# A change to a kernel

A Trainium2 kernel in raw Bass. Each change is traced through the code before it is run; then its result is given, and at the end why.

## The inputs

The reference program's inputs, by name, type and shape:

~~~text
L0_attn_hidden_states: float32 [4, 1024, 128]
L0_attn_W_in: float32 [512, 128]
L0_attn_W_out: float32 [128, 256]
L0_attn_conv_w_fwd: float32 [256, 4]
L0_attn_conv_b_fwd: float32 [256]
L0_attn_Wx_fwd: float32 [96, 256]
L0_attn_Wdt_fwd: float32 [256, 64]
L0_attn_bdt_fwd: float32 [256]
L0_attn_A_log_fwd: float32 [256, 16]
L0_attn_D_fwd: float32 [256]
L0_attn_conv_w_rev: float32 [256, 4]
L0_attn_conv_b_rev: float32 [256]
L0_attn_Wx_rev: float32 [96, 256]
L0_attn_Wdt_rev: float32 [256, 64]
L0_attn_bdt_rev: float32 [256]
L0_attn_A_log_rev: float32 [256, 16]
L0_attn_D_rev: float32 [256]
L0_ffn_weight: float32 [128, 128]
L0_ffn_ln_gamma: float32 [128]
L0_ffn_ln_beta: float32 [128]
~~~

## The kernel

This version passes the check below. Parts that the changes do not touch are left out, as marked.

~~~python
import concourse.bass as bass
from concourse import mybir
from contextlib import ExitStack
BATCH, SEQ, MODEL = 4, 1024, 128
INNER, STATES, TAPS, RANK = 256, 16, 4, 64
P = 128
DT = INNER // P
CHUNK = 512
CHUNKS = SEQ // CHUNK
TT = CHUNK // P
TILES = BATCH * SEQ // P
FWD, REV = 0, 1
# ... lines 13 to 24 stand in the diff
ADDED_AT = ((), (), ()) + ((0,), (1, 2)) + tuple((n - 2,) for n in range(5, STATES))
EXPS_AHEAD = 1
B_AHEAD = 3
DA_BANKS = 3
# ... lines 29 to 40 left out
def build(nc, h, w_in, w_out, conv_w_f, conv_b_f, wx_f, wdt_f, bdt_f, alog_f, d_f,
# ... lines 42 to 49 left out
    with ExitStack() as ctx:
        def sb(name, shape, dt=f32):
            return ctx.enter_context(nc.sbuf_tensor(name, shape, dt))
        def pb(name, shape):
            return ctx.enter_context(nc.psum_tensor(name, shape, f32))
        def sem(name):
# ... lines 56 to 67 stand in the diff
        d_col = sb("d_col", [P, 2, DT])
        neg_a = sb("neg_a", [P, 2, DT, STATES])
        gamma_col = sb("gamma_col", [P, 1])
        beta_col = sb("beta_col", [P, 1])
        w_raw = sb("w_raw", [P, P])
# ... lines 73 to 81 stand in the diff
        dtx = sb("dtx", [P, 2, DT, CHUNK])
        bc_parts = sb("bc_parts", [P, 2, CHUNK], bf16)
        x_dbl = sb("x_dbl", [P, CHUNK])
# ... lines 85 to 108 left out
        x1 = sb("x1", [P, TILES, P])
        xn_t = sb("xn_t", [P, TILES * P])
        part_max = sb("part_max", [P, TILES // TT])
        half = sb("half", [P, TILES])
        tiny = sb("tiny", [P, 16])
        w_in_raw = ch[:, 0, :, :].rearrange("p a t -> p (a t)")[:, 0:4 * P].rearrange("p (q m) -> p q m", q=4)
        w_out_raw = ch[:, 1, 0, 0:INNER]
# ... lines 116 to 123 left out
        y_ps = pb("y_ps", [P, DT, CHUNK])
        da_ps = pb("da_ps", [P, DA_BANKS, CHUNK])
# ... lines 126 to 133 stand in the diff
         rstd1_ready, bias1_ready, x1_ready, x1_kept, mv2_ready, rstd2_ready, bias2_ready, xn_ready, xn_ps, xn_sb, max_ready, all_max,
# ... lines 135 to 142 stand in the diff
             "rstd1_ready bias1_ready x1_ready x1_kept mv2_ready rstd2_ready bias2_ready xn_ready xn_ps xn_sb max_ready all_max "
             "w_sum w_sum_all wq_ready bias_last_ready clipped out_ps z_ready mv_last_ready "
# ... lines 145 to 148 left out
        def following(b, s):
            return (b, s + 1) if s + 1 < NG else (b + 1, 0)
        def prepares(prepare, b, s, n, last):
            nxt = following(b, s)
            if not (last and s == NG - 1):
                for stage, step in LATER_STAGES.items():
                    if step == n:
                        prepare(*nxt, stage)
            if not (last and s >= NG - 2):
                for stage, step in FIRST_STAGES.items():
                    if step == n:
                        prepare(*following(*nxt), stage)
# ... lines 161 to 172 left out
            return slice(c * CHUNK, (c + 1) * CHUNK)
        def in_scan_order(ap, s):
# ... lines 175 to 182 stand in the diff
        def last_column(s):
            return CHUNK - 1 if GROUPS[s][0] == FWD else 0
        @block.sync
        def _(sp):
            sp.dma_start(h_in[:], h_tiles[0]).then_inc(h_in_ready, 16)
            sp.dma_start(w_in_raw, w_in.rearrange("(q p) m -> p q m", p=P)).then_inc(w_in_in, 16)
# ... lines 189 to 192 left out
            def load_conv(g, loaded):
                cw, cb = directions[g][:2]
                sp.dma_start(conv_w[:, g], cw.rearrange("(a p) k -> p a k", p=P)).then_inc(loaded, 16)
                per_channel(conv_b[:, g], cb).then_inc(loaded, 16)
# ... lines 197 to 217 left out
            def store_rows(b, s):
                sp.wait_ge(x_dbl_sb, NG * b + s + 1)
                sp.dma_start(bc_rows[s], x_dbl[0:2 * STATES, :]).then_inc(rows_stored, 16)
# ... lines 221 to 231 left out
            def batch(b, first, last):
                for s in range(NG):
                    if s == 0 and not last:
                        sp.wait_ge(ht_ps, CHUNKS * (b + 1))
                        sp.dma_start(h_in[:], tokens_of(b + 1)).then_inc(h_in_ready, 16)
                    if s == 2:
                        if not first:
                            sp.wait_ge(resid_ready, CHUNKS * b)
                        sp.dma_start(h_res[:], tokens_of(b)).then_inc(h_res_ready, 16)
                    load_c(b, s, POOL_C[s][0])
                    for n in range(STATES):
# ... lines 243 to 245 left out
                        if n == ROWS_AT and not (last and s == NG - 1):
                            store_rows(*following(b, s))
# ... lines 248 to 255 left out
        def _(pool):
            nc.gpsimd.memset(ident[:], 0.0).then_inc(ident_zero, 1)
            pool.wait_ge(ident_zero, 1)
# ... lines 259 to 266 stand in the diff
            nc.gpsimd.memset(half[:], -0.5).then_inc(half_ready, 1)
            pool.wait_ge(half_ready, 1)
            def times_b(b, s, n):
# ... lines 270 to 273 left out
                if not (isinstance(group, int) and group == 0 and n < RING):
                    pool.wait_ge(scanned, DT * (STATES * group + n - RING + 1))
                nc.gpsimd.tensor_tensor(dbx[:, n % RING], dtx[:, s % 2],
                                        b_ring[:, n % RING, :].unsqueeze(1).to_broadcast([P, DT, CHUNK]),
                                        ALU.mult).then_inc(dbx_ready, 1)
            def times_c(b, s, n):
# ... lines 280 to 283 left out
                if not (isinstance(group, int) and group == 0 and n < RING):
                    pool.wait_ge(summed, STATES * group + n - RING + 1)
                nc.gpsimd.tensor_tensor(ch[:, n % RING], hs[:, n % RING],
                                        c_ring[:, slot, :].unsqueeze(1).to_broadcast([P, DT, CHUNK]),
                                        ALU.mult).then_inc(ch_pool, 1)
            def inverse_deviation(e, mv, mv_ready, rstd, rstd_ready, eps):
                pool.wait_ge(mv_ready, 2 * (e + 1))
                nc.gpsimd.tensor_tensor(rstd[:], mv[:, :, 1], half[:, 0:TT], ALU.pow).then_inc(rstd_ready, 1)
            def batch(b, first, last):
                for s in range(NG):
                    for n in range(STATES):
                        if first and s == 1 and n == 0:
                            pool.wait_ge(w_sum, 1)
                            nc.gpsimd.partition_all_reduce(tiny[:, 1:2], tiny[:, 0:1], P, REDUCE.add).then_inc(w_sum_all, 1)
# ... lines 298 to 317 left out
            for c in range(BATCH):
                pool.wait_ge(mv_last_ready, 2 * (c + 1))
                t = slice(c * TILES // BATCH, (c + 1) * TILES // BATCH)
                nc.gpsimd.tensor_tensor(rstd_last[:, t], mv_last[:, t, 1], half[:, t],
                                        ALU.pow).then_inc(rstd_last_ready, 1)
        @block.scalar
        def _(act):
            nc.scalar.preload_act_table_set(SILU)
# ... lines 326 to 339 stand in the diff
                    act.wait_ge(g_ready, CHUNKS * b)
                act.wait_ge(z_ps, DT * CHUNKS * b + j + 1)
                nc.scalar.copy(silu_z[:, a, c * CHUNK:(c + 1) * CHUNK], pre[:]).then_inc(z_raw, 1)
            def prepare(b, s, stage):
                q = NG * b + s
# ... lines 345 to 366 stand in the diff
                    if not zero:
                        act.wait_ge(u_ps, 2 * q)
                        act.wait_ge(bc_rest_ready, q)
                        act.wait_ge(rows_stored, 16 * q)
                    nc.scalar.copy(x_dbl[:], pre[:]).then_inc(x_dbl_sb, 1)
                    if not (isinstance(q, int) and q < 2):
                        act.wait_ge(c_ps_ready, vector_c(b, s - 1) if s else vector_c(b - 1, NG - 1))
                    nc.scalar.copy(bc_parts[0:64, par], pre[0:64, :]).then_inc(bc_hi, 1)
                if stage == "middle":
                    act.wait_ge(bc_rest_ready, q + 1)
                    nc.scalar.copy(bc_parts[32:64, par], bc_rest[32:64, :]).then_inc(bc_mid, 1)
                if stage in ("take u0", "take u1"):
                    a = int(stage[-1])
# ... lines 380 to 386 stand in the diff
                    act.wait_ge(u_taken, 4 * (q + 1))
                    nc.scalar.activation(sp_e[:], sp_e[:], ACT.Exp, scale=-1.0).then_inc(sp_e_ready, 1)
                if stage == "square":
                    act.wait_ge(sp_e_ready, q + 1)
                    nc.scalar.activation(sp_s[:], sp_e[:], ACT.Square, bias=minus_three_quarters[:]).then_inc(sp_square, 1)
                if stage == "ln":
                    nc.scalar.activation(sp_l[:], sp_e[:], ACT.Ln, bias=above_one[:]).then_inc(sp_l_ready, 1)
            def silu_of_z(b, c):
                act.wait_ge(z_raw, DT * CHUNKS * (b + 1))
                part = silu_z[:, :, c * CHUNK:(c + 1) * CHUNK]
                nc.scalar.activation(part, part, ACT.Silu).then_inc(silu_z_ready, 1)
            def keep_state(b, s, n):
                act.wait_ge(scanned, DT * (STATES * (NG * b + s) + n + 1))
                nc.scalar.copy(carry[:, :, n:n + 1],
                               hs[:, n % RING, :, last_column(s):last_column(s) + 1]).then_inc(carried, 1)
            def normalise(b_e, h_e):
                e = 2 * b_e + h_e
                act.wait_ge(bias1_ready, e + 1)
                for j in range(TT):
                    nc.scalar.activation(xn[:, j, :], resid[:, j, :], ACT.Identity, scale=rstd1[:, j:j + 1],
                                         bias=bias1[:, j:j + 1]).then_inc(x1_ready, 1)
            def normalise_again(b_e, h_e):
# ... lines 409 to 411 left out
                for j in range(TT):
                    nc.scalar.activation(xn[:, j, :], xn[:, j, :], ACT.Identity, scale=rstd2[:, j:j + 1],
                                         bias=bias2[:, j:j + 1]).then_inc(xn_ready, 1)
            def keep_x1(b_e, h_e):
# ... lines 416 to 419 left out
                nc.scalar.copy(dst, xn[:]).then_inc(x1_kept, 1)
            def norm_out(b_e, h_e):
# ... lines 422 to 425 left out
                nc.scalar.activation(dst, pre[:], ACT.Identity,
                                     scale=gamma_col[:], bias=beta_col[:]).then_inc(xn_sb, 1)
            def batch(b, first, last):
                for s in range(NG):
# ... lines 430 to 433 left out
                    for n in range(STATES):
# ... lines 435 to 437 left out
                        if n == FIRST_STAGES["silu"]:
                            last_half += EXPS_AHEAD
                        if n == FIRST_STAGES["silu"] + 1:
                            first_half += EXPS_AHEAD
                        for half in range(first_half, last_half + 1):
                            state, a = divmod(half, DT)
                            if half >= DA_BANKS:
                                act.wait_ge(scanned, DT * STATES * group + half - DA_BANKS + 1)
                            elif not (first and s == 0):
                                same_bank = max(k for k in range(DT * STATES) if k % DA_BANKS == half)
                                act.wait_ge(scanned, DT * STATES * (group - 1) + same_bank + 1)
                            nc.scalar.activation(da_ps[:, half % DA_BANKS, :], dt[:, s % 2, a, :], ACT.Exp,
                                                 scale=neg_a[:, g, a, state:state + 1]).then_inc(da_ready, 1)
                        if n >= 2 and s in (0, 2):
                            keep_state(b, s, n - 2)
                        elif n < 2 and s in (1, 3):
                            keep_state(b, s - 1, n - 2 + STATES)
# ... lines 455 to 471 stand in the diff
                                normalise(of, h_e)
                            if n == CLOSING["scale2"]:
                                normalise_again(of, h_e)
                            if n == CLOSING["keep"]:
# ... lines 476 to 505 stand in the diff
            act.wait_ge(cols_in, 16 * 5)
            batches(act, batch)
# ... lines 508 to 512 left out
            for c in range(BATCH):
                act.wait_ge(bias_last_ready, c + 1)
                for m in range(per * c, per * (c + 1)):
                    ins = nc.scalar.activation(z_last[:, m, :], z_last[:, m, :], ACT.Identity,
                                               scale=rstd_last[:, m:m + 1], bias=bias_last[:, m:m + 1])
                ins.then_inc(final_ready, 1)
        @block.vector
        def _(dve):
            small = [0]
            def chained(ins):
                small[0] += 1
                ins.then_inc(small_dve, 1)
                dve.wait_ge(small_dve, small[0])
            dve.wait_ge(ident_ready, 1)
            chained(nc.vector.tensor_tensor(xn[:, 0, 0:32], ident[:, 0:32], ident[:, 32:64], ALU.add))
# ... lines 528 to 542 stand in the diff
                nc.vector.tensor_copy(wx_rev_t[:].rearrange("p a m -> p (a m)"), pre[:, 0:DT * P]).then_inc(weights_sb, 1)
            def constants():
                dve.wait_ge(a_exp, 1)
                nc.vector.tensor_scalar(neg_a[:], neg_a[:], -1.0, None, ALU.mult).then_inc(a_ready, 1)
                for g in range(2):
                    for a in range(DT):
                        nc.vector.tensor_scalar(diag_d[:, g, a, :], ident[:], d_col[:, g, a:a + 1], None,
                                                ALU.mult).then_inc(diag_ready, 1)
            def quantise_weight():
                dve.wait_ge(w_sum_all, 1)
                chained(nc.vector.tensor_scalar(tiny[:, 2:3], tiny[:, 1:2], 1.0 / (P * P), None, ALU.mult))
                chained(nc.vector.tensor_scalar(tiny[:, 3:4], tiny[:, 2:3], QUANT_EPS, None, ALU.add))
                chained(nc.vector.reciprocal(tiny[:, 3:4], tiny[:, 3:4]))
                chained(nc.vector.tensor_scalar(w_q[:], w_raw[:], tiny[:, 3:4], ROUND, ALU.mult, ALU.add))
                chained(nc.vector.tensor_scalar(w_q[:], w_q[:], ROUND, 1.0, ALU.subtract, ALU.min))
                nc.vector.tensor_scalar(w_q[:], w_q[:], -1.0, None, ALU.max).then_inc(wq_ready, 1)
            def prepare(b, s, stage):
# ... lines 560 to 575 stand in the diff
                    nc.vector.tensor_tensor(bc_rest[:], x_dbl[0:64, :], bc_parts[0:64, par],
                                            ALU.subtract).then_inc(bc_rest_ready, 1)
                if stage == "third":
                    dve.wait_ge(bc_mid, q + 1)
                    nc.vector.tensor_tensor(bc_parts[64:96, par], bc_rest[32:64, :], bc_parts[32:64, par],
                                            ALU.subtract).then_inc(bc_ready, 1)
                if stage == "series":
                    dve.wait_ge(sp_square, q + 1)
                    nc.vector.scalar_tensor_tensor(sp_s[:], sp_s[:], 39.0 / 16.0, sp_e[:],
                                                   ALU.add, ALU.mult).then_inc(sp_cube, 1)
                if stage == "min":
                    dve.wait_ge(sp_cube, q + 1)
                    dve.wait_ge(sp_l_ready, q + 1)
                    nc.vector.scalar_tensor_tensor(sp_s[:], sp_l[:], 3.0, sp_s[:],
                                                   ALU.mult, ALU.min).then_inc(sp_min, 1)
                if stage == "dt":
                    dve.wait_ge(sp_min, q + 1)
                    if not (isinstance(q, int) and q < 2):
                        dve.wait_ge(da_ready, DT * STATES * (q - 1))
                    nc.vector.scalar_tensor_tensor(dt[:, par], sp_s[:], 1.0 / 3.0, sp_r[:],
                                                   ALU.mult, ALU.add).then_inc(dt_ready, 1)
                if stage == "dtx":
                    dve.wait_ge(dt_ready, q + 1)
                    dve.wait_ge(xs_ready, q + 1)
                    if not (isinstance(q, int) and q < 2):
                        dve.wait_ge(dbx_ready, STATES * (q - 1))
                    nc.vector.tensor_tensor(dtx[:, par], dt[:, par], xs[:, par], ALU.mult).then_inc(dtx_ready, 1)
            def times_c(b, s, n):
# ... lines 604 to 608 left out
                nc.vector.tensor_tensor(ch[:, n % RING], hs[:, n % RING],
                                        c_ps[:, vector_c(0, s, n) % C_BANKS, :].unsqueeze(1).to_broadcast([P, DT, CHUNK]),
                                        ALU.mult).then_inc(ch_vector, 1)
# ... lines 612 to 623 left out
            def aggregate(mv, mv_ready):
                for j in range(TT):
                    ins = nc.vector.bn_aggr(mv[:, j, :], stats[:, j, :])
# ... lines 627 to 669 left out
            def batch(b, first, last):
                for s in range(NG):
# ... lines 672 to 674 left out
                    for n in range(STATES):
# ... lines 676 to 681 left out
                        for a in range(DT):
# ... lines 683 to 701 left out
                            nc.vector.tensor_tensor_scan(in_scan_order(hs[:, n % RING, a, :], s),
                                                         in_scan_order(da_ps[:, da_bank(n, a), :], s),
                                                         in_scan_order(dbx[:, n % RING, a, :], s),
                                                         initial, ALU.mult, ALU.add).then_inc(scanned, 1)
# ... lines 706 to 713 left out
                        if not (first and s == 0 and n == 0):
# ... lines 715 to 718 left out
                        if n == CLOSING["gate"] and s == 0 and not first:
# ... lines 720 to 722 left out
                        if s == 0 and not first:
# ... lines 724 to 726 left out
                        if n == CLOSING["largest"] and s == 0 and not first:
                            largest(b - 1, 1)
# ... lines 729 to 747 stand in the diff
            gate(BATCH - 1, 3)
            for n in range(STATES):
# ... lines 750 to 755 left out
            gamma, inverse, scale_in, scale_out, scale, limit, minus_limit = (tiny[:, k:k + 1] for k in range(5, 12))
# ... lines 757 to 759 left out
            nc.vector.tensor_scalar(limit, gamma, (QB - QUANT_EPS) / QB, None, ALU.mult).then_inc(small_dve, 1)
            small[0] += 1
            chained(nc.vector.tensor_scalar(minus_limit, gamma, -(QB - QUANT_EPS) / QB, None, ALU.mult))
# ... lines 763 to 777 left out
            def last_sum(c):
                t0 = c * per
                for i in range(2):
# ... lines 781 to 783 left out
                    nc.vector.scalar_tensor_tensor(z_last[:, t, :].rearrange("p t m -> p (t m)"), last_bank(j),
                                                   scale, x1[:, t, :].rearrange("p t m -> p (t m)"),
                                                   ALU.mult, ALU.add).then_inc(z_ready, 1)
# ... lines 787 to 792 left out
                for m in range(per):
                    ins = nc.vector.bn_aggr(mv_last[:, t0 + m, :], stats_last[:, t0 + m, :])
                ins.then_inc(mv_last_ready, 1)
                dve.wait_ge(mv_last_ready, 2 * c + 1)
                nc.vector.tensor_scalar(mv_last[:, t0:t0 + per, 1], mv_last[:, t0:t0 + per, 1], LN1_EPS, None,
                                        ALU.add).then_inc(mv_last_ready, 1)
            def last_bias(c):
                t = slice(c * per, (c + 1) * per)
                dve.wait_ge(rstd_last_ready, c + 1)
                nc.vector.scalar_tensor_tensor(bias_last[:, t], mv_last[:, t, 0], -1.0, rstd_last[:, t],
                                               ALU.mult, ALU.mult).then_inc(bias_last_ready, 1)
# ... lines 804 to 807 left out
            last_bias(BATCH - 1)
# ... lines 809 to 818 stand in the diff
                pe.wait_ge(raw_zero, 1)
                for a in range(DT):
                    nc.tensor.transpose(y_ps[:, 1, a * P:(a + 1) * P], w_out_raw[:, a * P:(a + 1) * P], ident[:])
                    ins = nc.tensor.transpose(y_ps[:, 1, (2 + a) * P:(3 + a) * P], wx_raw[:, 0, a * P:(a + 1) * P], ident[:])
                ins.then_inc(weights_ps, 1)
                for g in range(2):
                    for a in range(DT):
# ... lines 826 to 832 stand in the diff
            def wx_half(g, a):
                return w_mix_t[:, 2 + a, :] if g == FWD else wx_rev_t[:, a, :]
            def transpose_h(b, c):
                if c == 0:
# ... lines 837 to 883 stand in the diff
                g, c = GROUPS[s]
                pe.wait_ge(xs_ready, NG * b + s + 1)
                if pre_before:
                    pe.wait_ge(*pre_before)
                for a in range(DT):
                    ins = nc.tensor.matmul(pre[:], wx_half(g, a), xs[:, s % 2, a, :], start=a == 0, stop=a == DT - 1)
                ins.then_inc(x_dbl_ps, 1)
            def make_u(b, s, a):
                q = NG * b + s
                bank = pre[:]
                if a == 0:
# ... lines 895 to 901 stand in the diff
            def broadcast_c(b, s, n):
                group, k = NG * b + s, vector_c(0, s, n)
                if n == 0:
                    pe.wait_ge(bc_ready, group + 1)
                if not (isinstance(b, int) and b == 0 and k < C_BANKS):
                    pe.wait_ge(ch_vector, NVC * b + k - C_BANKS + 1)
                nc.tensor.matmul(c_ps[:, k % C_BANKS, :], select[:, n, :], bc_parts[:, s % 2],
                                 start=True, stop=True).then_inc(c_ps_ready, 1)
            def add_state(b, s, n):
                wait_c_product(pe, b, s, n)
                for a in range(DT):
                    ins = nc.tensor.matmul(y_ps[:, a, :], ident[:], ch[:, n % RING, a, :], start=False,
                                           stop=n == STATES - 1 and s != 1)
                ins.then_inc(summed, 1)
            def start_sum(b, s, first):
                g, c = GROUPS[s]
                if s == 0 and first:
                    pe.wait_ge(weights_sb, 2)
                    pe.wait_ge(diag_ready, 4)
                elif s == 0:
                    pe.wait_ge(g_ready, CHUNKS * b)
                elif s == 1:
                    pe.wait_ge(y_saved, b + 1)
                elif s == 3:
                    pe.wait_ge(g_ready, CHUNKS * b + 1)
                for a in range(DT):
                    nc.tensor.matmul(y_ps[:, a, :], diag_d[:, g, a, :], xs[:, s % 2, a, :], start=s != 2, stop=False)
                    if s == 3:
                        nc.tensor.matmul(y_ps[:, a, :], ident[:], y_fwd[:, a, :], start=False, stop=False)
            def output_product(b, h_e, last):
                e = 2 * b + h_e
                pe.wait_ge(g_ready, e + 1)
                if h_e == 0 and last:
                    pe.wait_ge(u_taken, 4 * NG * BATCH)
                elif h_e == 0:
                    pe.wait_ge(u_taken, 4 * (NG * (b + 1) + 1))
                elif last:
                    pe.wait_ge(xn_sb, e)
                else:
                    pe.wait_ge(u_taken, 4 * (NG * (b + 1) + 2))
                for t in range(TT):
                    for a in range(DT):
                        ins = nc.tensor.matmul(pre[:, t * P:(t + 1) * P], gated[:, a, t * P:(t + 1) * P],
                                               w_mix_t[:, a, :], start=a == 0, stop=a == DT - 1)
                ins.then_inc(o_ps, 1)
            def transpose_norm(b, h_e):
                e = 2 * b + h_e
                pe.wait_ge(xn_ready, TT * (e + 1))
# ... lines 950 to 965 stand in the diff
                        if n not in POOL_C[s]:
                            broadcast_c(b, s, n)
                        if not (last and s == NG - 1):
# ... lines 969 to 993 stand in the diff
                            add_state(b, s - 1, n - 2 + STATES)
                        elif n < 2 and not first:
                            add_state(b - 1, NG - 1, n - 2 + STATES)
                        if n == CLOSING["start sum"]:
                            start_sum(b, s, first)
                        for m in ADDED_AT[n]:
# ... lines 1000 to 1021 stand in the diff
            add_state(BATCH - 1, NG - 1, STATES - 1)
# ... lines 1023 to 1026 left out
            for j in range(2 * BATCH):
                pe.wait_ge(clipped, j + 1)
                bank = last_bank(j)
                for t in range(TT):
                    k = (j * TT + t) * P
                    ins = nc.tensor.matmul(bank[:, t * P:(t + 1) * P], xn_t[:, k:k + P], w_q[:], start=True, stop=True)
                ins.then_inc(out_ps, 1)
# ... lines 1034 to 1051 left out
~~~

## The check

Each version is built for the chip and then run in the instruction-level simulator with its race detector on. The run must end, and the outputs must be finite and agree with the reference within bounds. A version can fail by a data race, a semaphore race, a deadlock, NaN or inf, wrong values, a read of memory that it has not written, or a refusal by the build. The simulator fills memory that was never written with NaN and refuses most reads of bytes that still belong to an earlier tile.

## Change 1, to the kernel above

~~~diff
--- before.py
+++ after.py
@@ -13,12 +13,14 @@
 GROUPS = ((FWD, 0), (FWD, 1), (REV, 1), (REV, 0))
 NG = len(GROUPS)
 RING = 4
-FIRST_STAGES = {"tap0": 10, "tap1": 11, "tap2": 11, "tap3": 13, "silu": 14, "x_dbl": 15}
+TRANSPOSE_REV, COPY_REV = (4, 5), (5, 6)
+FIRST_STAGES = {"silu": 14, "x_dbl": 15}
 LATER_STAGES = {"copy x_dbl": 0, "rest": 0, "u0": 1, "u1": 2, "take u0": 2, "middle": 3, "third": 3,
                 "take u1": 4, "exp": 5, "square": 7, "series": 6, "ln": 7, "min": 7, "dt": 8, "dtx": 12}
-CONVOLVE = (11, 12, 12, 11)
-PROJECTIONS = {"z0": 6, "z1": 8, "z2": 4, "z3": 7, "h0": 8, "h1": 10, "x0": 4, "x1": 5, "x2": 8, "x3": 9}
-PROJECTIONS_READ = {"z0": 8, "z1": 10, "z2": 6, "z3": 8, "h0": 11, "h1": 12, "x0": 6, "x1": 8, "x2": 10, "x3": 12}
+CONVOLVE = ((9, 10), (8, 10), (9, 11), (6, 8))
+CONVOLVE_READ = ((10, 12), (9, 12), (10, 13), (7, 10))
+PROJECTIONS = {"z0": 5, "z1": 7, "z2": 4, "z3": 6, "h0": 4, "h1": 6}
+PROJECTIONS_READ = {"z0": 6, "z1": 8, "z2": 5, "z3": 7, "h0": 5, "h1": 8}
 CLOSING = {"save": 3, "start sum": 3, "gate": 1, "output": 4, "residual": 5, "mean1": 6, "deviation1": 6,
            "bias1": 7, "scale1": 8, "statistics2": 8, "mean2": 9, "deviation2": 9, "keep": 9,
            "bias2": 10, "scale2": 11, "transpose": 12, "affine": 14, "largest": 14}
@@ -56,12 +58,13 @@
             return ctx.enter_context(nc.semaphore(name))
         ident = sb("ident", [P, P])
         select = sb("select", [P, STATES, P], bf16)
-        w_in_t = sb("w_in_t", [P, 2 * INNER])
+        w_z_t = sb("w_z_t", [P, INNER])
+        w_conv = sb("w_conv", [P, 2, TAPS, INNER])
+        w_scaled = sb("w_scaled", [P, 2, TAPS, DT, P])
         w_mix_t = sb("w_mix_t", [P, 4, P])
         wx_rev_t = sb("wx_rev_t", [P, DT, P])
         wdt_t = sb("wdt_t", [P, 2, DT, P])
         diag_d = sb("diag_d", [P, 2, DT, P])
-        diag_conv = sb("diag_conv", [P, 2, TAPS, P])
         conv_w = sb("conv_w", [P, 2, DT, TAPS])
         conv_b = sb("conv_b", [P, 2, DT])
         bdt = sb("bdt", [P, 2, DT])
@@ -73,9 +76,8 @@
         w_q = sb("w_q", [P, P])
         h_in = sb("h_in", [P, SEQ // P, P])
         h_res = sb("h_res", [P, SEQ // P, P])
-        h_t = sb("h_t", [P, SEQ])
         PAD = TAPS - 1
-        x_pad = sb("x_pad", [P, DT, PAD + SEQ + PAD])
+        h_t = sb("h_t", [P, PAD + SEQ + PAD])
         silu_z = sb("silu_z", [P, DT, SEQ])
         xs = sb("xs", [P, 2, DT, CHUNK])
         dt = sb("dt", [P, 2, DT, CHUNK])
@@ -126,8 +128,8 @@
         c_ps = pb("c_ps", [P, 2, CHUNK])
         pre = pb("pre", [P, CHUNK])
         (w_in_in, conv_in, weights_in, dt_cols_in, cols_in, ident_zero, ident_ready, pads_ready, raw_zero, half_ready, small_dve, select_ready, weights_ps,
-         weights_sb, a_exp, a_ready, diag_ready, h_in_ready, h_res_ready, ht_ps, ht_sb, x_ps, x_sb, z_ps,
-         z_raw, silu_z_ready, diag_conv_ready, conv_ps, conv_sb, tap0, conv, xs_ready, x_dbl_ps, x_dbl_sb, bc_hi, bc_rest_ready, bc_mid, bc_ready,
+         weights_sb, a_exp, a_ready, diag_ready, h_in_ready, h_res_ready, ht_ps, ht_sb, z_ps,
+         z_raw, silu_z_ready, scaled_ready, w_conv_ps, w_conv_sb, conv_ps, conv_sb, xs_ready, x_dbl_ps, x_dbl_sb, bc_hi, bc_rest_ready, bc_mid, bc_ready,
          u_ps, u_taken, sp_e_ready, sp_l_ready, sp_square, sp_cube, sp_min, dt_ready, dtx_ready,
          rows_stored, dbx_ready, da_ready, scanned, carried, c_ps_ready, ch_vector,
          ch_pool, summed, y_saved, g_ready, o_ps, resid_ready, stats_ready, mv1_ready,
@@ -135,8 +137,8 @@
          w_sum, w_sum_all, wq_ready, bias_last_ready, clipped, out_ps, z_ready, mv_last_ready,
          rstd_last_ready, final_ready, stored) = [sem(n) for n in (
              "w_in_in conv_in weights_in dt_cols_in cols_in ident_zero ident_ready pads_ready raw_zero half_ready small_dve select_ready weights_ps "
-             "weights_sb a_exp a_ready diag_ready h_in_ready h_res_ready ht_ps ht_sb x_ps x_sb z_ps "
-             "z_raw silu_z_ready diag_conv_ready conv_ps conv_sb tap0 conv xs_ready x_dbl_ps x_dbl_sb bc_hi bc_rest_ready bc_mid bc_ready "
+             "weights_sb a_exp a_ready diag_ready h_in_ready h_res_ready ht_ps ht_sb z_ps "
+             "z_raw silu_z_ready scaled_ready w_conv_ps w_conv_sb conv_ps conv_sb xs_ready x_dbl_ps x_dbl_sb bc_hi bc_rest_ready bc_mid bc_ready "
              "u_ps u_taken sp_e_ready sp_l_ready sp_square sp_cube sp_min dt_ready dtx_ready "
              "rows_stored dbx_ready da_ready scanned carried c_ps_ready ch_vector "
              "ch_pool summed y_saved g_ready o_ps resid_ready stats_ready mv1_ready "
@@ -175,8 +177,6 @@
             return ap if GROUPS[s][0] == FWD else ap[:, ::-1]
         def da_bank(n, a):
             return (DT * n + a) % DA_BANKS
-        def first_x_bank(j):
-            return (da_ps[:, 0, :], da_ps[:, 1, :], c_ps[:, 0, :], c_ps[:, 1, :])[j]
         def last_bank(j):
             return (c_ps[:, 0, :], c_ps[:, 1, :], y_ps[:, 0, :], y_ps[:, 1, :],
                     da_ps[:, 0, :], da_ps[:, 1, :], da_ps[:, 2, :], pre[:])[j]
@@ -259,8 +259,8 @@
             nc.gpsimd.affine_select(out=ident[:], in_=ident[:], compare_op=ALU.not_equal, fill=1.0, base=0,
                                     pattern=[[-1, P]], channel_multiplier=1).then_inc(ident_ready, 1)
             nc.gpsimd.memset(wdt_raw[:, :, :, 0:RANK], 0.0).then_inc(raw_zero, 1)
-            nc.gpsimd.memset(x_pad[:, :, 0:PAD], 0.0).then_inc(pads_ready, 1)
-            nc.gpsimd.memset(x_pad[:, :, PAD + SEQ:], 0.0).then_inc(pads_ready, 1)
+            nc.gpsimd.memset(h_t[:, 0:PAD], 0.0).then_inc(pads_ready, 1)
+            nc.gpsimd.memset(h_t[:, PAD + SEQ:], 0.0).then_inc(pads_ready, 1)
             nc.gpsimd.memset(bc_parts[:], 0.0).then_inc(pads_ready, 1)
             nc.gpsimd.memset(above_one[:], 1.0 + 2.0 ** -23).then_inc(pads_ready, 1)
             nc.gpsimd.memset(minus_three_quarters[:], -0.75).then_inc(pads_ready, 1)
@@ -326,14 +326,11 @@
             def copy_ht(b, c):
                 act.wait_ge(ht_ps, CHUNKS * b + c + 1)
                 bank = c_ps[:, c, :] if isinstance(b, int) and b == 0 else pre[:]
-                nc.scalar.copy(h_t[:, c * CHUNK:(c + 1) * CHUNK], bank).then_inc(ht_sb, 1)
-            def copy_x(b, j):
-                c, a = divmod(j, DT)
-                if j == 0 and not (isinstance(b, int) and b == 0):
-                    act.wait_ge(conv, (TAPS - 1) * NG * b)
-                act.wait_ge(x_ps, DT * CHUNKS * b + j + 1)
-                bank = first_x_bank(j) if isinstance(b, int) and b == 0 else pre[:]
-                nc.scalar.copy(x_pad[:, a, PAD + c * CHUNK:PAD + (c + 1) * CHUNK], bank).then_inc(x_sb, 1)
+                nc.scalar.copy(h_t[:, PAD + c * CHUNK:PAD + (c + 1) * CHUNK], bank).then_inc(ht_sb, 1)
+            def copy_w_conv(g, half):
+                act.wait_ge(w_conv_ps, 2 * g + half + 1)
+                bank = y_ps[:, half, :] if g == FWD else pre[:]
+                nc.scalar.copy(w_conv[:, g, 2 * half:2 * half + 2, :].rearrange("p k e -> p (k e)"), bank).then_inc(w_conv_sb, 1)
             def copy_z(b, j):
                 a, c = divmod(j, CHUNKS)
                 if j == 0 and not (isinstance(b, int) and b == 0):
@@ -345,22 +342,15 @@
                 g, c = GROUPS[s]
                 par = s % 2
                 zero = isinstance(q, int) and q == 0
-                if stage == "tap0":
-                    act.wait_ge(x_sb, DT * (CHUNKS * b + (1 if s == 0 else CHUNKS)))
-                    if zero:
-                        act.wait_ge(pads_ready, 5)
-                    if not (isinstance(q, int) and q < 2):
+                if stage in ("take conv0", "take conv1"):
+                    a = int(stage[-1])
+                    act.wait_ge(conv_ps, DT * q + a + 1)
+                    if a == 0 and not (isinstance(q, int) and q < 2):
                         act.wait_ge(summed, STATES * (q - 2) + 1)
                         act.wait_ge(dtx_ready, q - 1)
-                    at = c * CHUNK + (0 if g == FWD else 2 * PAD)
-                    nc.scalar.activation(xs[:, par, 1, :], x_pad[:, 1, at:at + CHUNK], ACT.Identity,
-                                         scale=conv_w[:, g, 1, 0:1], bias=conv_b[:, g, 1:2]).then_inc(tap0, 1)
-                if stage == "take conv":
-                    act.wait_ge(conv_ps, q + 1)
-                    nc.scalar.activation(xs[:, par, 0, :], pre[:], ACT.Identity, bias=conv_b[:, g, 0:1]).then_inc(conv_sb, 1)
+                    nc.scalar.activation(xs[:, par, a, :], pre[:], ACT.Identity, bias=conv_b[:, g, a:a + 1]).then_inc(conv_sb, 1)
                 if stage == "silu":
-                    act.wait_ge(conv_sb, q + 1)
-                    act.wait_ge(conv, (TAPS - 1) * (q + 1))
+                    act.wait_ge(conv_sb, DT * (q + 1))
                     nc.scalar.activation(xs[:, par], xs[:, par], ACT.Silu).then_inc(xs_ready, 1)
                 if stage == "copy x_dbl":
                     act.wait_ge(x_dbl_ps, q + 1)
@@ -380,7 +370,7 @@
                     act.wait_ge(u_ps, 2 * q + a + 1)
                     if not zero and a == 0:
                         act.wait_ge(dt_ready, q)
-                    u = first_x_bank(3) if zero and a else pre[:]
+                    u = c_ps[:, 1, :] if zero and a else pre[:]
                     nc.scalar.activation(sp_e[:, a], u, ACT.Abs, bias=bdt[:, g, a:a + 1]).then_inc(u_taken, 1)
                     nc.scalar.activation(sp_r[:, a], u, ACT.Relu, bias=bdt[:, g, a:a + 1]).then_inc(u_taken, 1)
                 if stage == "exp":
@@ -455,17 +445,15 @@
                         if n == CLOSING["save"] and s == 1:
                             act.wait_ge(summed, STATES * group)
                             nc.scalar.copy(y_fwd[:], y_ps[:]).then_inc(y_saved, 1)
+                        if first and s == 0 and n in COPY_REV:
+                            copy_w_conv(REV, COPY_REV.index(n))
                         for j in range(DT * CHUNKS):
                             if n == PROJECTIONS_READ[f"z{j}"] and s == j // 2:
                                 copy_z(b, j)
-                        if s == 1 and not last:
+                        if s == 2 and not last:
                             for c in range(CHUNKS):
                                 if n == PROJECTIONS_READ[f"h{c}"]:
                                     copy_ht(b + 1, c)
-                        if s == 2 and not last:
-                            for j in range(DT * CHUNKS):
-                                if n == PROJECTIONS_READ[f"x{j}"]:
-                                    copy_x(b + 1, j)
                         if s == NG - 1 or (s == 0 and not first):
                             of, h_e = (b, 0) if s else (b - 1, 1)
                             if n == CLOSING["scale1"]:
@@ -476,30 +464,28 @@
                                 keep_x1(of, h_e)
                             if n == CLOSING["affine"]:
                                 norm_out(of, h_e)
-                        if n == CONVOLVE[s] + 2 and not (last and s >= NG - 2):
-                            prepare(*following(*following(b, s)), "take conv")
+                        for a in range(DT):
+                            if n == CONVOLVE_READ[s][a] and not (last and s >= NG - 2):
+                                prepare(*following(*following(b, s)), f"take conv{a}")
                         prepares(prepare, b, s, n, last)
                         if n == FIRST_STAGES["silu"]:
                             if s in (1, 2):
                                 silu_of_z(b, 2 - s)
                             nc.scalar.preload_act_table_set(EXP_LN)
             copy_ht(0, 0)
-            copy_x(0, 0)
-            copy_x(0, 1)
+            copy_w_conv(FWD, 0)
+            copy_ht(0, 1)
             act.wait_ge(conv_in, 16 * 2)
-            prepare(0, 0, "tap0")
-            prepare(0, 0, "take conv")
-            copy_ht(0, 1)
+            prepare(0, 0, "take conv0")
+            prepare(0, 0, "take conv1")
             prepare(0, 0, "silu")
             nc.scalar.preload_act_table_set(EXP_LN)
-            copy_x(0, 2)
-            copy_x(0, 3)
-            prepare(0, 1, "tap0")
             act.wait_ge(dt_cols_in, 16 * 6)
             for stage in LATER_STAGES:
                 prepare(0, 0, stage)
             nc.scalar.activation(neg_a[:], neg_a[:], ACT.Exp).then_inc(a_exp, 1)
-            prepare(0, 1, "take conv")
+            prepare(0, 1, "take conv0")
+            prepare(0, 1, "take conv1")
             prepare(0, 1, "silu")
             nc.scalar.preload_act_table_set(EXP_LN)
             act.wait_ge(a_ready, 1)
@@ -528,15 +514,21 @@
             chained(nc.vector.tensor_tensor(xn[:, 0, 0:32], xn[:, 0, 0:32], ident[:, 64:96], ALU.add))
             nc.vector.tensor_copy(select[:], xn[:, 0, STATES:2 * STATES].unsqueeze(2).to_broadcast([P, STATES, P])
                                   ).then_inc(select_ready, 1)
-            dve.wait_ge(weights_ps, 1)
-            nc.vector.tensor_copy(w_in_t[:], y_ps[:, 0, :]).then_inc(weights_sb, 1)
-            def make_diag_conv(g):
+            def scale_w_in(g):
                 for k in range(TAPS):
-                    nc.vector.tensor_scalar(diag_conv[:, g, k, :], ident[:], conv_w[:, g, 0, k:k + 1], None,
-                                            ALU.mult).then_inc(diag_conv_ready, 1)
+                    for a in range(DT):
+                        ins = nc.vector.tensor_scalar(w_scaled[:, g, k, a, :], w_in_raw[:, a, :], conv_w[:, g, a, k:k + 1], None,
+                                                      ALU.mult)
+                    if k % 2:
+                        ins.then_inc(scaled_ready, 1)
+            dve.wait_ge(w_in_in, 16)
             dve.wait_ge(conv_in, 16 * 2)
-            make_diag_conv(FWD)
+            scale_w_in(FWD)
+            dve.wait_ge(w_conv_ps, 2)
+            nc.vector.tensor_copy(w_conv[:, FWD, 2:4, :].rearrange("p k e -> p (k e)"), y_ps[:, 1, :]).then_inc(w_conv_sb, 1)
             def copy_weights():
+                dve.wait_ge(weights_ps, 1)
+                nc.vector.tensor_copy(w_z_t[:], c_ps[:, 0, 0:INNER]).then_inc(weights_sb, 1)
                 dve.wait_ge(weights_ps, 4)
                 nc.vector.tensor_copy(w_mix_t[:].rearrange("p a m -> p (a m)"), y_ps[:, 1, :]).then_inc(weights_sb, 1)
                 nc.vector.tensor_copy(wdt_t[:].rearrange("p g a m -> p (g a m)"), da_ps[:, 2, :]).then_inc(weights_sb, 1)
@@ -560,16 +552,6 @@
                 q = NG * b + s
                 g, c = GROUPS[s]
                 par = s % 2
-                if stage in ("tap1", "tap2", "tap3"):
-                    k = int(stage[-1])
-                    if k == 1:
-                        dve.wait_ge(tap0, q + 1)
-                    else:
-                        dve.wait_ge(conv, (TAPS - 1) * q + k - 1)
-                    at = c * CHUNK + (k if g == FWD else 2 * PAD - k)
-                    nc.vector.scalar_tensor_tensor(xs[:, par, 1, :], x_pad[:, 1, at:at + CHUNK],
-                                                   conv_w[:, g, 1, k:k + 1], xs[:, par, 1, :],
-                                                   ALU.mult, ALU.add).then_inc(conv, 1)
                 if stage == "rest":
                     dve.wait_ge(x_dbl_sb, q + 1)
                     dve.wait_ge(bc_hi, q + 1)
@@ -729,19 +711,14 @@
                         prepares(prepare, b, s, n, last)
                         if first and s == 1 and n == 4:
                             quantise_weight()
-            for stage in ("tap1", "tap2", "tap3"):
-                prepare(0, 0, stage)
             copy_weights()
-            prepare(0, 1, "tap1")
             prepare(0, 0, "rest")
-            prepare(0, 1, "tap2")
             prepare(0, 0, "third")
-            prepare(0, 1, "tap3")
             for stage in ("series", "min", "dt", "dtx"):
                 prepare(0, 0, stage)
             constants()
             dve.wait_ge(cols_in, 16 * 5)
-            make_diag_conv(REV)
+            scale_w_in(REV)
             nc.vector.tensor_reduce(tiny[:, 0:1], w_raw[:], X, ALU.add, apply_absolute_value=True).then_inc(w_sum, 1)
             batches(dve, batch)
             times_c(BATCH - 1, NG - 1, STATES - 1)
@@ -809,10 +786,18 @@
         @block.tensor
         def _(pe):
             pe.wait_ge(ident_ready, 1)
-            def transpose_w_in():
-                pe.wait_ge(w_in_in, 16)
-                for q in range(4):
-                    ins = nc.tensor.transpose(y_ps[:, 0, q * P:(q + 1) * P], w_in_raw[:, q, :], ident[:])
+            def transpose_scaled(g, half):
+                pe.wait_ge(scaled_ready, 2 * g + half + 1)
+                bank = y_ps[:, half, :] if g == FWD else pre[:]
+                for k in range(2 * half, 2 * half + 2):
+                    for a in range(DT):
+                        at = ((k % 2) * DT + a) * P
+                        ins = nc.tensor.transpose(bank[:, at:at + P], w_scaled[:, g, k, a, :], ident[:])
+                ins.then_inc(w_conv_ps, 1)
+            def transpose_w_z():
+                pe.wait_ge(ht_sb, 2)
+                for q in range(DT):
+                    ins = nc.tensor.transpose(c_ps[:, 0, q * P:(q + 1) * P], w_in_raw[:, DT + q, :], ident[:])
                 ins.then_inc(weights_ps, 1)
             def transpose_weights():
                 pe.wait_ge(weights_in, 16 * 9)
@@ -826,7 +811,7 @@
                         k = DT * g + a
                         ins = nc.tensor.transpose(da_ps[:, 2, k * P:(k + 1) * P], wdt_raw[:, g, a, :], ident[:])
                 ins.then_inc(weights_ps, 1)
-                pe.wait_ge(conv_sb, 1)
+                pe.wait_ge(conv_sb, 2)
                 for a in range(DT):
                     ins = nc.tensor.transpose(pre[:, a * P:(a + 1) * P], wx_raw[:, 1, a * P:(a + 1) * P], ident[:])
                 ins.then_inc(weights_ps, 1)
@@ -837,47 +822,37 @@
                     pe.wait_ge(h_in_ready, 16 * (b + 1))
                     if not (isinstance(b, int) and b == 0):
                         pe.wait_ge(z_raw, DT * CHUNKS * b)
+                        pe.wait_ge(u_taken, 4 * (NG * b))
                 elif not (isinstance(b, int) and b == 0):
                     pe.wait_ge(ht_sb, CHUNKS * b + c)
                 bank = c_ps[:, c, :] if isinstance(b, int) and b == 0 else pre[:]
                 for t in range(TT):
                     ins = nc.tensor.transpose(bank[:, t * P:(t + 1) * P], h_in[:, c * TT + t, :], ident[:])
                 ins.then_inc(ht_ps, 1)
-            def project_x(b, j):
-                c, a = divmod(j, DT)
-                bank = pre[:]
-                if isinstance(b, int) and b == 0:
-                    pe.wait_ge(ht_sb, c + 1)
-                    bank = first_x_bank(j)
-                elif j == 0:
-                    pe.wait_ge(ht_sb, CHUNKS * (b + 1))
-                    pe.wait_ge(u_taken, 4 * NG * b)
-                else:
-                    pe.wait_ge(x_sb, DT * CHUNKS * b + j)
-                nc.tensor.matmul(bank, w_in_t[:, a * P:(a + 1) * P], h_t[:, c * CHUNK:(c + 1) * CHUNK],
-                                 start=True, stop=True).then_inc(x_ps, 1)
             def project_z(b, j, first=False):
                 a, c = divmod(j, CHUNKS)
                 if j == 0 and first:
-                    pe.wait_ge(u_taken, 4 * 2)
+                    pe.wait_ge(w_conv_sb, 4)
                 elif j == 0:
                     pe.wait_ge(resid_ready, CHUNKS * b)
                 elif j == 2:
                     pe.wait_ge(u_taken, 4 * (NG * b + 3))
                 else:
                     pe.wait_ge(z_raw, DT * CHUNKS * b + j)
-                nc.tensor.matmul(pre[:], w_in_t[:, INNER + a * P:INNER + (a + 1) * P],
-                                 h_t[:, c * CHUNK:(c + 1) * CHUNK], start=True, stop=True).then_inc(z_ps, 1)
-            def convolve(b, s, pre_before):
+                nc.tensor.matmul(pre[:], w_z_t[:, a * P:(a + 1) * P],
+                                 h_t[:, PAD + c * CHUNK:PAD + (c + 1) * CHUNK], start=True, stop=True).then_inc(z_ps, 1)
+            def convolve(b, s, a, pre_before):
                 g, c = GROUPS[s]
                 q = NG * b + s
-                pe.wait_ge(x_sb, DT * (CHUNKS * b + (1 if s == 0 else CHUNKS)))
-                pe.wait_ge(diag_conv_ready, TAPS * (g + 1))
-                if pre_before:
+                if a == 0:
+                    pe.wait_ge(ht_sb, CHUNKS * (b + 1))
+                    pe.wait_ge(w_conv_sb, 2 * (g + 1))
                     pe.wait_ge(*pre_before)
+                else:
+                    pe.wait_ge(conv_sb, DT * q + 1)
                 for k in range(TAPS):
                     at = c * CHUNK + (k if g == FWD else 2 * PAD - k)
-                    ins = nc.tensor.matmul(pre[:], diag_conv[:, g, k, :], x_pad[:, 0, at:at + CHUNK],
+                    ins = nc.tensor.matmul(pre[:], w_conv[:, g, k, a * P:(a + 1) * P], h_t[:, at:at + CHUNK],
                                            start=k == 0, stop=k == TAPS - 1)
                 ins.then_inc(conv_ps, 1)
             def make_x_dbl(b, s, pre_before=None):
@@ -895,7 +870,7 @@
                     pe.wait_ge(x_dbl_sb, q + 1)
                     pe.wait_ge(bc_hi, q + 1)
                 elif isinstance(q, int) and q == 0:
-                    bank = first_x_bank(3)
+                    bank = c_ps[:, 1, :]
                 else:
                     pe.wait_ge(u_taken, 4 * q + 2)
                 nc.tensor.matmul(bank, wdt_t[:, GROUPS[s][0], a, :], x_dbl[:], start=True, stop=True).then_inc(u_ps, 1)
@@ -950,16 +925,15 @@
                 if isinstance(b, int) and b == BATCH - 1:
                     pe.wait_ge(resid_ready, e + 1)
                 elif h_e == 0:
-                    pe.wait_ge(conv_sb, NG * (b + 1) + 2)
+                    pe.wait_ge(conv_sb, DT * (NG * (b + 1) + 2))
                 else:
-                    pe.wait_ge(conv_sb, NG * (b + 1) + 3)
+                    pe.wait_ge(conv_sb, DT * (NG * (b + 1) + 3))
                 for t in range(TT):
                     ins = nc.tensor.transpose(pre[:, t * P:(t + 1) * P], xn[:, t, :], ident[:])
                 ins.then_inc(xn_ps, 1)
             def batch(b, first, last):
-                before_conv = ((z_raw, DT * CHUNKS * b + 2),
-                               (ht_sb, CHUNKS * (b + 2)) if not last else (z_raw, DT * CHUNKS * (b + 1)),
-                               (x_sb, DT * CHUNKS * (b + 2)), (resid_ready, 2 * b + 1))
+                before_conv = ((z_raw, DT * CHUNKS * b + 2), (z_raw, DT * CHUNKS * (b + 1)),
+                               (ht_sb, CHUNKS * (b + 2)), (resid_ready, 2 * b + 1))
                 before_x_dbl = ((xn_sb, 2 * b) if not first else None, None, None, (xn_sb, 2 * b + 1))
                 for s in range(NG):
                     for n in range(STATES):
@@ -969,25 +943,26 @@
                             for a in range(DT):
                                 if n == LATER_STAGES[f"u{a}"]:
                                     make_u(*following(b, s), a)
-                        if n == CONVOLVE[s] and not (last and s >= NG - 2):
-                            convolve(*following(*following(b, s)), before_conv[s])
+                        for a in range(DT):
+                            if n == CONVOLVE[s][a] and not (last and s >= NG - 2):
+                                convolve(*following(*following(b, s)), a, before_conv[s])
                         if s == NG - 1 or (s == 0 and not first):
                             of, h_e = (b, 0) if s else (b - 1, 1)
                             if n == CLOSING["output"]:
                                 output_product(of, h_e, last and s == NG - 1)
                             if n == CLOSING["transpose"]:
                                 transpose_norm(of, h_e)
+                        if first and s == 0 and n in TRANSPOSE_REV:
+                            half = TRANSPOSE_REV.index(n)
+                            pe.wait_ge(*((w_conv_sb, 2 + half) if half else (u_taken, 4 * 2)))
+                            transpose_scaled(REV, half)
                         for j in range(DT * CHUNKS):
                             if n == PROJECTIONS[f"z{j}"] and s == j // 2:
                                 project_z(b, j, first)
-                        if s == 1 and not last:
+                        if s == 2 and not last:
                             for c in range(CHUNKS):
                                 if n == PROJECTIONS[f"h{c}"]:
                                     transpose_h(b + 1, c)
-                        if s == 2 and not last:
-                            for j in range(DT * CHUNKS):
-                                if n == PROJECTIONS[f"x{j}"]:
-                                    project_x(b + 1, j)
                         if n == FIRST_STAGES["x_dbl"] and not (last and s >= NG - 2):
                             make_x_dbl(*following(*following(b, s)), before_x_dbl[s])
                         if n < 2 and s:
@@ -1000,22 +975,19 @@
                             add_state(b, s, m)
             transpose_h(0, 0)
             transpose_h(0, 1)
-            transpose_w_in()
-            pe.wait_ge(weights_sb, 1)
-            project_x(0, 0)
-            project_x(0, 1)
-            convolve(0, 0, (pads_ready, 5))
+            transpose_scaled(FWD, 0)
+            transpose_scaled(FWD, 1)
+            transpose_w_z()
+            convolve(0, 0, 0, (pads_ready, 5))
+            convolve(0, 0, 1, None)
             transpose_weights()
-            project_x(0, 2)
-            project_x(0, 3)
             pe.wait_ge(weights_sb, 4)
             pe.wait_ge(select_ready, 1)
             make_x_dbl(0, 0, (weights_sb, 4))
             make_u(0, 0, 0)
-            pe.wait_ge(x_sb, DT * CHUNKS)
             make_u(0, 0, 1)
-            pe.wait_ge(select_ready, 1)
-            convolve(0, 1, (u_taken, 4))
+            convolve(0, 1, 0, (u_taken, 4))
+            convolve(0, 1, 1, None)
             make_x_dbl(0, 1)
             batches(pe, batch)
             add_state(BATCH - 1, NG - 1, STATES - 2)
~~~

### Trace

1. The hunks, in order.
 - Constants: taps leave `FIRST_STAGES`; `TRANSPOSE_REV`, `COPY_REV` are new; `CONVOLVE` and `CONVOLVE_READ` hold two steps per group; z and h steps move and the x projections go.
 - SBUF: `w_in_t`, `diag_conv`, `x_pad` go; `w_z_t`, `w_conv`, `w_scaled` come; `h_t` gains pads.
 - Semaphores: `x_ps x_sb diag_conv_ready tap0 conv` go; `scaled_ready w_conv_ps w_conv_sb` come. `first_x_bank` goes.
 - Pool: pads are written in `h_t`.
 - ACT: `copy_w_conv`, `take conv0/1`, `u` bank `c_ps[:, 1]`, `copy_ht` at s=2, a new prologue.
 - DVE: `scale_w_in`, one copy of `w_conv`, `w_z_t` in `copy_weights`; the taps go.
 - PE: `transpose_scaled`, `transpose_w_z`, two-part `convolve`, new waits in `transpose_h`, `project_z`, `transpose_norm`, a new prologue.

2. Names and space. Tuple and string both read `z_ps, z_raw, silu_z_ready, scaled_ready, w_conv_ps, w_conv_sb, conv_ps, conv_sb, xs_ready`, so they agree. Per partition, bytes added: 1024 + 8192 + 8192 + 24; removed: 2048 + 4096 + 8240. Net growth is 3048 bytes. Other allocations are left out, so the total cannot be formed.

3. Is the folded convolution the same function? `w_scaled[:, g, k, a]` is rows `a*128+p` of `w_in` times `conv_w[p, g, a, k]`. The transpose places it at `((k % 2) * DT + a) * P`, which is column 256(k%2)+128a. The copy into `w_conv[:, g, 2*half:2*half+2, :]` reads that as (k, e). `convolve` takes `w_conv[:, g, k, a*P:...]`. FWD offset `c*CHUNK + k` over a 3-column pad gives h[t-3+k]; REV `2*PAD - k` gives h[t+3-k]. The largest end is 512+6+512 = 1030, the width of `h_t`. Equal to projecting and then convolving, zero pads included.

4. Prologue banks. PE puts h chunks in `c_ps` 0 and 1, then FWD halves in `y_ps` 0 and 1 after `scaled_ready` 1 and 2. The DVE increments come after k=1 and k=3. ACT copies `y_ps[0]` after `w_conv_ps` 1; DVE copies `y_ps[1]` after 2. `transpose_w_z` rewrites `c_ps[0]` after `ht_sb` 2, so both h copies are done. It reads `w_in_raw` with no wait on `w_in_in`; PE has already passed `scaled_ready`, which DVE raised after `dve.wait_ge(w_in_in, 16)`. `convolve(0,0,0)` waits `ht_sb` 2, `w_conv_sb` 2, `pads_ready` 5. `transpose_weights` then overwrites `y_ps[1]`, already freed by `w_conv_sb` 2, the total of ACT's and DVE's single increments. REV increments need later PE work, so no other increment can meet that wait.

5. ACT lost its `pads_ready` wait. Does it write `bc_parts` or read `above_one` before Pool's memset? `take conv0` waits `conv_ps` 1, and PE produced it only after `pads_ready` 5. Everything concerned comes later on ACT. Closed.

6. `pre` and `c_ps[1]` in the prologue. Conv a=0 goes to `pre`; a=1 waits `conv_sb` 1; the wx transpose waits `conv_sb` 2; `make_x_dbl` waits `weights_sb` 4, the sum of w_z, w_mix, wdt, wx_rev. u1 of group 0 goes to `c_ps[1]`, last read by `copy_ht(0, 1)` and covered by `ht_sb` 2. Its own reader is covered by `convolve(0, 1, 0, (u_taken, 4))` before any `broadcast_c`. Conv a=1 of group 1 waits `conv_sb` 3, raised by ACT's `take conv0`. `c_ps[0]`, read by DVE for `w_z_t`, is covered by `weights_sb` 4. `da_ps[2]` is rewritten by ACT only after `a_ready`, which follows DVE's wdt copy.

7. `w_in_raw` lies in `ch` slot 0, and `scale_w_in(REV)` reads it late. Can a product overwrite it first? DVE's own products follow it behind a wait on `scanned`, which DVE's later scans raise; a Pool product uses `hs`, which DVE scans only afterwards. `load_conv` REV data rests on `dve.wait_ge(cols_in, 16 * 5)`; the line issuing that load is left out, but the removed `make_diag_conv(REV)` read it behind the same wait.

8. First batch, s=0, REV weights. PE n=4 waits `u_taken` 8 (ACT n=4) and `scaled_ready` 3, and writes `pre`. ACT n=5 copies, giving `w_conv_sb` 3. PE n=5 waits 3 and writes half 1, then z0 waits 4, which ACT gives at n=6. Can ACT at n=6 need PE past that point? The `half` bounds are left out. If they run one half past state 6, half 14 waits `scanned` 12, the scans through state 5. DVE reaches these with products through state 3, whose `c_ps` is issued at PE n=3. No cycle. On ACT n=6 `copy_w_conv` precedes `copy_z`, the right order.

9. Is `h_t` overwritten while batch b still reads it? The readers are z0..z3 (s=0, s=1) and convolutions for (b,2) at s=0 and (b,3) at s=1. `transpose_h(b+1, 0)` sits at s=2, n=4 and waits `z_raw` 4(b+1) and `u_taken` 16(b+1). ACT's copy waits on `ht_ps`, which that later PE work raises; the Trainium skill's TensorE page says matmuls complete in program order. Also, `take conv1` of (b,3) came earlier on ACT. The next batch's first convolution waits `ht_sb` 2(b+2).

10. `pre` in steady state.
 - s=0: output 4, z0 5 (after `resid_ready` 2b), z1 7, conv 9 after `z_raw` 4b+2, conv1 10 after `conv_sb`, transpose 12 after `conv_sb` 2(4b+3), x_dbl 15.
 - s=1: z2 4, z3 6, conv 8 after `z_raw` 4b+4, conv1 10.
 - s=2: h0 4, h1 6 after `ht_sb` 2(b+1)+1, conv 9 after `ht_sb`, conv1 11.
 - s=3: output 4, conv 6 after `resid_ready` 2b+1, conv1 8, transpose 12 after `conv_sb` 2(4(b+1)+2).
 Each writer waits for the previous reader. ACT's reads follow the same sequence.

11. Tightest blocks for deadlock. At s=0, PE n=10 waits for ACT's `take conv0` at n=10, and PE n=12 for `take conv1` at n=12. By the same half count ACT n=12 needs scans through state 11, so DVE's product 9 and six states summed; PE at n=11 has added state 9. PE n=5 waits for DVE's residual at n=5, whose products need nothing beyond PE n=4 and the `c_ps` of n=5, issued before z0. No cycle.

12. `xs` reuse. `take conv0` waits `summed` 16(q-2)+1 and `dtx_ready` q-1. `start_sum` of q-2 precedes its first `summed`, and the x_dbl product is older. `take conv1` follows on the same engine, and `silu` waits `conv_sb` 2(q+1). Closed.

13. Weighing. No fault was found. The riskiest new access is ACT's rewrite of `h_t` at s=2, closed by `pe.wait_ge(z_raw, DT * CHUNKS * b)` and PE order ahead of `ht_ps`. The remaining doubts are the unseen space total, with 3 KB of growth, and the half bounds in left-out lines. The forecast is a pass.

Verdict before the run: it passes the check (chance of passing: 86 in 100).

### Result

The version passed the check. It also gave the right result on a Trainium2 chip.

## Why change 1 passed

A near version deadlocked:

~~~text
DeadlockException: Deadlock detected!
simulate(): machine quiescent with 54 timeline(s) still parked — deadlock:
  core 0 I-113: parked on SemWait { wait: SyncWait { sync_type: semaphore, id: 146, ant_name: Some("dbx_ready"), wait_mode: sem_ge_imm, wait_value: Some(12), wait_reg: None }, receive_overhead_ns: 0 }
  core 0 I-1972: parked on SemWait { wait: SyncWait { sync_type: semaphore, id: 121, ant_name: Some("z_ps"), wait_mode: sem_ge_imm, wait_value: Some(1), wait_reg: None }, receive_overhead_ns: 8 }
[cut]
~~~

From that version to this one:

~~~diff
--- before.py
+++ after.py
@@ -446,4 +446,6 @@
                             act.wait_ge(summed, STATES * group)
                             nc.scalar.copy(y_fwd[:], y_ps[:]).then_inc(y_saved, 1)
+                        if first and s == 0 and n in COPY_REV:
+                            copy_w_conv(REV, COPY_REV.index(n))
                         for j in range(DT * CHUNKS):
                             if n == PROJECTIONS_READ[f"z{j}"] and s == j // 2:
@@ -463,6 +465,4 @@
                             if n == CLOSING["affine"]:
                                 norm_out(of, h_e)
-                        if first and s == 0 and n in COPY_REV:
-                            copy_w_conv(REV, COPY_REV.index(n))
                         for a in range(DT):
                             if n == CONVOLVE_READ[s][a] and not (last and s >= NG - 2):
@@ -944,8 +944,4 @@
                                 if n == LATER_STAGES[f"u{a}"]:
                                     make_u(*following(b, s), a)
-                        if first and s == 0 and n in TRANSPOSE_REV:
-                            half = TRANSPOSE_REV.index(n)
-                            pe.wait_ge(*((w_conv_sb, 2 + half) if half else (u_taken, 4 * 2)))
-                            transpose_scaled(REV, half)
                         for a in range(DT):
                             if n == CONVOLVE[s][a] and not (last and s >= NG - 2):
@@ -957,4 +953,8 @@
                             if n == CLOSING["transpose"]:
                                 transpose_norm(of, h_e)
+                        if first and s == 0 and n in TRANSPOSE_REV:
+                            half = TRANSPOSE_REV.index(n)
+                            pe.wait_ge(*((w_conv_sb, 2 + half) if half else (u_taken, 4 * 2)))
+                            transpose_scaled(REV, half)
                         for j in range(DT * CHUNKS):
                             if n == PROJECTIONS[f"z{j}"] and s == j // 2:
~~~

The easiest place to break is the single bank `pre` in the first batch, s=0. The second REV half and the z projections share it, and PE and ACT wait on each other there.

At n=5 PE transposes half 1 into `pre`. `project_z(b, 0, first)` then waits `pe.wait_ge(w_conv_sb, 4)`. The fourth increment comes only from ACT's `copy_w_conv(REV, 1)` at n=6, because `COPY_REV` is (5, 6). `PROJECTIONS_READ["z0"]` is also 6, so at that step ACT also runs `copy_z(b, 0)`, which waits `z_ps` 1.

This version has `if first and s == 0 and n in COPY_REV:` before the z loop, so ACT gives the increment before it waits.

The near version placed the copy after `copy_z`. ACT waited for `z_ps` 1, PE waited for `w_conv_sb` 4, and neither could move. The message shows I-1972 parked on `z_ps` with wait value 1; it names no engine, so this is likely ACT's `copy_z`. The `dbx_ready` 12 wait is likely a downstream stall.

The rule comes from the code: one engine's waits block its later increments. The PE lines also moved, but at n=4 and 5 of the first s=0 no convolution or output product runs, so that move changes nothing.

The trace in hindsight. The forecast was right. Step 8 decided it: it followed `w_conv_sb` 3 and 4 and closed on "On ACT n=6 `copy_w_conv` precedes `copy_z`, the right order", exactly the order that the near version lacked. Step 13 nevertheless named the `h_t` rewrite as the riskiest access. Recounted: net growth 17432 - 14384 = 3048 bytes; half 14 waits `scanned` 12; the largest end in `h_t` is 1030. Steps 8 and 11 guessed the bounds of `half`, whose lines are left out; step 7 rested on the unseen load of the REV weights; step 2 left the space total open. The pass settles that the kernel fits and that these waits complete in the run.

To carry over. When a bank is handed between two engines inside one loop step, list each engine's waits and increments in printed order, and check that the increment the other engine needs comes before any wait on that engine's next result.
